# A change to a kernel

A Trainium2 kernel in raw Bass. Each change is traced through the code before it is run; then its result is given, and at the end why.

## The inputs

From the reference program:

~~~python
kernel_name = 'mk_decoder_postln_d1_seqx_r4_7a6b06'
~~~

The reference program's inputs, by name, type and shape:

~~~text
x: float32 [16, 256, 512]
ctx_2048: float32 [16, 256, 512]
L0_attn_Wq: float32 [512, 512]
L0_attn_Wk: float32 [512, 512]
L0_attn_Wv: float32 [512, 512]
L0_attn_Wo: float32 [512, 512]
L0_attn_lambda_q1: float32 [16]
L0_attn_lambda_k1: float32 [16]
L0_attn_lambda_q2: float32 [16]
L0_attn_lambda_k2: float32 [16]
L0_attn_subln_weight: float32 [32]
L0_xattn_Wq: float32 [256, 256]
L0_xattn_bq: float32 [256]
L0_xattn_Wk: float32 [256, 256]
L0_xattn_bk: float32 [256]
L0_xattn_Wv: float32 [256, 256]
L0_xattn_bv: float32 [256]
L0_xattn_Wo: float32 [256, 256]
L0_xattn_bo: float32 [256]
L0_ffn_W_up: float32 [2048, 512]
L0_ffn_W_gate: float32 [2048, 512]
L0_ffn_W_down: float32 [512, 2048]
~~~

## The kernel

This version passes the check below. Parts that the changes do not touch are left out, as marked.

~~~python
from contextlib import ExitStack
import concourse.bass as bass
from concourse import mybir
f32, f16, f8 = mybir.dt.float32, mybir.dt.float16, mybir.dt.float8e4
ALU, ACT, AX = mybir.AluOpType, mybir.ActivationFunctionType, mybir.AxisListType
P = 128
NB, T, D = 16, 256, 512
TB, KB = T // P, D // P
HEADS = 16
HD = D // HEADS // 2
NM = 2 * HEADS
CH = T
HC = CH // HEADS
E = 2048
EB = E // P
# ... lines 16 to 19 left out
W_UP = 256.0
P_SHIFT = 32.0
ROWS_A = 96
ROWS_B = 98
GROUPS = 8
GCOLS = 1024
CHUNK = 1024
# ... lines 27 to 71 stand in the diff
        for c in range(n + AV_LAG + 2):
            g = c // per + LOOK[st]
            if c < n:
                o.append(("S", st, c))
            o.extend(late.pop(c, []))
            if c < n and g < GROUPS:
                at = g * A_ITEMS[st] + (c % per) * share
                o.extend(("A", st, at + i) for i in range(share))
                if c % per == per - 1:
                    o.append(("TM", st, g))
                    late.setdefault(c + 1, []).append(("T", st, g))
# ... lines 83 to 90 stand in the diff
                if st == 1:
                    o.append(("AVE", 1, done))
                    if done % 4 == 3:
                        late.setdefault(c + 1, []).append(("R1", done // 4))
                        late.setdefault(c + 2, []).append(("R1N", done // 4))
                elif done % 4 == 3:
# ... lines 97 to 128 stand in the diff
assert len(B_ITEMS) % 2 == 0 and len(A_RING) % 2 == 0 and len(SUMS) % 2 == 0
LAST_IN_SLOT = {n: [s for s in B_ITEMS[n::2] if s[0] != "GAP"][-1] for n in range(2)}
# ... lines 131 to 139 stand in the diff
class Signal:
    def __init__(self, sem, keys, step=1, base=0):
        self.sem, self.step, self.keys, self.base = sem, step, list(keys), base
        self.place = {k: n + 1 for n, k in enumerate(self.keys)}
        assert len(self.place) == len(self.keys)
    def at(self, batch, key):
        return batch * (len(self.keys) * self.step) + (self.place[key] * self.step + self.base)
def decoder_kernel(nc, xT, x, ctx_in, wa, wx, w_ffn, sub_w, lam_in, b_qk, b_v, b_o, out):
    ctx = ExitStack()
    with ctx:
        def sb(name, shape, dt):
            return ctx.enter_context(nc.sbuf_tensor(name, shape, dt))
        def sem(name):
            return ctx.enter_context(nc.semaphore(name))
# ... lines 154 to 164 left out
        xr = area_act[:, 4096:5120].rearrange("p (b n) -> p b n", b=TB)
        x2 = area_act[:, 5120:6144].rearrange("p (b n) -> p b n", b=TB)
        attn = area_act[:, 6144:7168]
        work = area_act[:, 7168:8192]
# ... lines 169 to 175 left out
        act_h = sb("act_h", [P, 1024], f16)
        act_l = sb("act_l", [P, 1024], f16)
        ctx_h = sb("ctx_h", [P, 1024], f16)
        ctx_l = sb("ctx_l", [P, 1024], f16)
        qk_h = sb("qk_h", [P, 2048], f16)
        qk_l = sb("qk_l", [P, 2048], f16)
        sums = sb("sums", [P, 2, 1056], f32)
        v1 = sb("v1", [P, TB * HEADS, 65], f16)
        v2 = sb("v2", [P, KB * HEADS, 33], f16)
        fx_h = sb("fx_h", [P, 1024], f16)
        fx_l = sb("fx_l", [P, 1024], f16)
# ... lines 187 to 225 left out
        def bank_b(s):
            return ps_b[:, slot_b[s], :]
# ... lines 228 to 248 left out
        b_full = Signal(sem("b_full"), [s for s in B_ITEMS if s[0] not in FFN_KINDS and s[0] != "GAP"])
# ... lines 250 to 253 left out
        hi_done = Signal(sem("hi_done"), keys("XS", "CS", "QK", "VV", "V2", "K2", "AT", "X1", "Q2", "OT"))
        lo_done = Signal(sem("lo_done"), keys("XS", "CS", "QK", "VV", "V2", "K2", "AT", "X1", "Q2", "OT"))
        full_done = Signal(sem("full_done"), keys("V2", "K2", "Q2"))
        y_done = Signal(sem("y_done"), [("LN1",), ("LN2",)])
# ... lines 258 to 260 left out
        sub_dve = Signal(sem("sub_dve"), [s for s in keys("SUB") if not sub_on_pool(*s[1:])])
        max_split = Signal(sem("max_split"), keys("TM"))
        ms_done = Signal(sem("ms_done"), keys("R1"))
        rms_done = Signal(sem("rms_done"), keys("R1"))
        attn_done = Signal(sem("attn_done"), keys("R1N", "R2"))
        var_done = Signal(sem("var_done"), [("LN1",), ("LN2",)])
# ... lines 267 to 273 stand in the diff
        tanh_done = Signal(sem("tanh_done"), range(EB // 2))
        hid_done = Signal(sem("hid_done"), range(EB // 2))
        hid_hi = Signal(sem("hid_hi"), range(EB // 2))
        hid_lo = Signal(sem("hid_lo"), range(EB // 2))
        fy_done = Signal(sem("fy_done"), range(TB))
# ... lines 279 to 281 left out
        flink = Signal(sem("flink"), [(s, k) for s in FFN for k in range(LINKS.get(s[0], 0))])
        def cast_of(st, c):
            return (cast_act if cast_on_act(st, c) else cast_dve), ("CAST", st, c)
        def sub_of(st, c):
            return (sub_pool if sub_on_pool(st, c) else sub_dve), ("SUB", st, c)
# ... lines 287 to 301 stand in the diff
        def chunk_index(st, c):
            return c if st == 1 else CHUNKS[1] + c
        def chunk_before(st, c, n):
            i = chunk_index(st, c) - n
            if i < 0:
                i += len(chunks)
# ... lines 308 to 316 stand in the diff
                if s[0] not in FFN_KINDS:
                    attention(0, s)
            with eng.Fori(1, NB) as b:
                for s in ORDER:
                    if s[0] in FFN_KINDS:
                        feed_forward(b - 1, s)
                    else:
                        attention(b, s)
            for s in FFN:
                feed_forward(NB - 1, s)
        @block.sync
        def _(sp):
            sp.dma_start(raw[0], wa).then_inc(s_w[0], 16)
            sp.dma_start(raw[1][:, 0:2048], wx).then_inc(s_w[0], 16)
            sp.dma_start(sub_sb, sub_w).then_inc(s_const, 16)
            sp.dma_start(b_qk_sb, b_qk).then_inc(s_const, 16)
            sp.dma_start(b_o_sb, b_o).then_inc(s_const, 16)
            sp.dma_start(bv_row[:, :], b_v.partition_broadcast(P)).then_inc(s_const, 16)
            sp.dma_start(lam_sb[:, :], lam_in.partition_broadcast(P)).then_inc(s_const, 16)
            sp.dma_start(raw[2], w_ffn[2]).then_inc(s_w[3], 16)
            sp.wait_ge(s_set, 1)
            sp.dma_start(raw[0], w_ffn[0]).then_inc(s_w[1], 16)
            sp.wait_ge(s_set, 2)
            sp.dma_start(raw[1], w_ffn[1]).then_inc(s_w[2], 16)
# ... lines 341 to 347 stand in the diff
                elif s[0] == "LOADX":
                    wait_last(sp, norm_done, b, ("LN2",))
                    sp.dma_start(xr, x[b, :, :].rearrange("(k p) t -> p k t", p=P)).then_inc(x_in.sem, 16)
                elif s[0] == "QK":
                    i = s[1]
                    if i == 0:
                        wait_last(sp, b_full, b, ("S", 2, CHUNKS[2] - 1))
                        if isinstance(b, int):
                            sp.wait_ge(s_set_pool, 7)
                    sp.wait_ge(hi_done.sem, hi_done.at(b, s))
                    sp.wait_ge(lo_done.sem, lo_done.at(b, s))
                    for which, op in ((0, q_op), (1, k_op)):
                        for r, half in enumerate((qk_h, qk_l, qk_h, qk_l) if which == 0 else (qk_h, qk_l, qk_l, qk_h)):
                            src = half[:, i * 1024:(i + 1) * 1024].rearrange("p (c w t) -> p c w t", c=2, w=2)
                            sp.dma_start(op[16 * r:16 * r + 16, i * 4096:(i + 1) * 4096], src[:, :, which, :])\
                                .then_inc(ops1_in[i].sem, 16)
                elif s[0] == "Q2":
                    sp.wait_ge(hi_done.sem, hi_done.at(b, s))
                    sp.wait_ge(lo_done.sem, lo_done.at(b, s))
                    for r, half in enumerate((qk_h, qk_l, qk_h, qk_l)):
                        sp.dma_start(q_op[16 * r:16 * r + 16, :], half[:, 0:1024].rearrange("p (c t) -> p c t", c=2))\
                            .then_inc(ops2_in.sem, 16)
                elif s[0] == "AT":
                    sp.wait_ge(b_full.sem, b_full.at(b, ("S", 1, CHUNKS[1] - 1)))
                    for r, half in enumerate((ctx_h, ctx_l, ctx_l, ctx_h)):
                        sp.dma_start(k_op[16 * r:16 * r + 16, :], half[:, :].rearrange("p (c t) -> p c t", c=2))\
                            .then_inc(ops2_in.sem, 16)
                elif s[0] == "T":
                    st, g = s[1], s[2]
                    sp.wait_ge(a_free.sem, a_free.at(b, s))
                    sp.dma_start(q_op[96:98, g * GCOLS:(g + 1) * GCOLS], mrow[:, g % NG, :])\
                        .then_inc(max_in[g % NG].sem, 16)
            def feed_forward(b, s):
                if s[0] == "FN":
                    tb = s[1]
                    sp.wait_ge(f_out.sem, f_out.at(b, tb))
                    sp.dma_start(out[b, tb * P:(tb + 1) * P, :], x2[:, tb, :]).then_inc(stored.sem, 16)
            run(sp, attention, feed_forward)
            sp.wait_ge(stored.sem, stored.at(NB - 1, 1))
        @block.tensor
        def _(pe):
# ... lines 389 to 399 left out
            def b_slot(b, s):
                n, peeled, own = B_ITEMS.index(s), isinstance(b, int), s[0] in FFN_KINDS
                before = [t for t in B_ITEMS[n % 2:n:2] if t[0] != "GAP"]
                if peeled:
                    before = [t for t in before if (t[0] in FFN_KINDS) == own]
                if before:
                    signal, key = b_release(before[-1])
                    shift = (before[-1][0] not in FFN_KINDS) - (not own)
                    pe.wait_ge(signal.sem, signal.at(b + shift, key))
                elif own:
                    signal, key = b_release(LAST_IN_SLOT[n % 2])
                    pe.wait_ge(signal.sem, signal.at(b, key))
                else:
                    signal, key = b_release(LAST_IN_SLOT[n % 2])
                    wait_last(pe, signal, b, key)
            def a_slot(b, s):
                n = A_RING.index(s)
                if n >= 2:
                    pe.wait_ge(a_free.sem, a_free.at(b, A_RING[n - 2]))
                else:
# ... lines 420 to 429 stand in the diff
                        cb = 2 * s[1] + c
                        for w in range(2):
                            last = product(dst[:, c * 512 + w * 256:c * 512 + w * 256 + 256],
# ... lines 433 to 445 stand in the diff
                        last = product(dst[:, tb * 256:(tb + 1) * 256],
# ... lines 447 to 456 stand in the diff
                        last = product(dst[:, ob * 512:(ob + 1) * 512],
                                       lambda k: (wx_h[:, w, k, ob * P:(ob + 1) * P], wx_l[:, w, k, ob * P:(ob + 1) * P]),
                                       lambda k: (hi[:, k * D:(k + 1) * D], lo[:, k * D:(k + 1) * D]), TB)
                    last.then_inc(b_full.sem, 1)
                elif kind == "A":
# ... lines 462 to 478 left out
                elif kind == "T":
                    st, g = s[1], s[2]
                    a_slot(b, s)
                    pe.wait_ge(max_split.sem, max_split.at(b, ("TM", st, g)))
                    pe.transpose(bank_a(s).bitcast(f16)[0:16, 0:P], mhl[:, g % NG, :], ident16[:, :])\
                        .then_inc(a_full.sem, 1)
                elif kind == "S":
# ... lines 486 to 501 left out
                    last.then_inc(b_full.sem, 1)
                elif kind == "AV":
# ... lines 504 to 511 left out
                    if c == 0:
                        need = ("VV",) if st == 1 else ("V2",)
                        pe.wait_ge(hi_done.sem, hi_done.at(b, need))
                        pe.wait_ge(lo_done.sem, lo_done.at(b, need))
                    signal, key = cast_of(st, c)
                    pe.wait_ge(signal.sem, signal.at(b, key))
                    signal, key = sub_of(st, c)
                    pe.wait_ge(signal.sem, signal.at(b, key))
                    buf = chunk_index(st, c) % NPH
                    start = first
                    for j in range(2):
                        for tb in range(TB if st == 1 else KB):
                            for kb in range(TB if st == 1 else 1):
                                for part in (prob_hi, prob_lo):
                                    if st == 1:
                                        col, r = j * 512 + kb * T + tb * P, j * TB + tb
                                        rhs, width = v1[:, kb * HEADS + c, :], 65
                                    else:
                                        col, r = j * 512 + tb * P, ((c // 2) % 2) * KB + tb
                                        rhs, width = v2[:, (2 * (c % 2) + j) * HEADS + c // 2, :], 33
                                    last = pe.matmul(ps_v[:, r * width:(r + 1) * width], part[buf][:, col:col + P],
# ... lines 533 to 546 stand in the diff
                        last = product(dst[:, tb * 512:(tb + 1) * 512],
# ... lines 548 to 554 stand in the diff
                            last = pe.transpose(dst[:, cb * D + tb * P:cb * D + tb * P + P],
                                                attn[:, tb * CH + cb * P:tb * CH + cb * P + P], ident[:, :])
                    last.then_inc(b_full.sem, 1)
            def take_wait(dst):
# ... lines 559 to 565 stand in the diff
                    for k in range(KB):
                        for tb in range(TB):
# ... lines 568 to 574 stand in the diff
                        pe.wait_ge(fx_hi.sem, fx_hi.at(b, ("FT",)))
                    dst = bank_b(s)
                    take_wait(dst[:, 0:1])
                    for j in range(2):
                        e = 2 * s[1] + j
                        for w in range(2):
                            for k in range(KB):
                                for half in (fx_h, fx_l):
                                    last = pe.matmul(dst[:, (2 * j + w) * T:(2 * j + w + 1) * T],
                                                     w8[:, w, k * E + e * P:k * E + e * P + P],
                                                     half[:, k * T:(k + 1) * T],
                                                     start=k == 0 and half is fx_h, stop=k == KB - 1 and half is fx_l)
                    last.then_inc(f_full.sem, 1)
                elif kind == "DN":
                    tb, p = s[1], s[2]
                    n = EB // D_PARTS
                    if p == 0:
                        if tb == 1:
                            pe.wait_ge(fy_done.sem, fy_done.at(b, 0))
                        else:
                            pe.wait_ge(hid_hi.sem, hid_hi.at(b, EB // 2 - 1))
                            pe.wait_ge(hid_lo.sem, hid_lo.at(b, EB // 2 - 1))
# ... lines 597 to 606 left out
        def _(act):
            act.wait_ge(s_w[0], 32)
            act.wait_ge(s_const, 80)
            for w in range(4):
                src = raw[0][:, w * 2048:(w + 1) * 2048]
                dst = wa_h[:, w, :, :].rearrange("p k n -> p (k n)")
                if w == 3:
                    act.wait_ge(s_set_pool, 4)
                act.activation(dst, src, ACT.Copy, scale=sub_s if w == 3 else W_UP)
            act.activation(wx_h[:, :, :, :].rearrange("p w k n -> p (w k n)"), raw[1][:, 0:2048], ACT.Copy, scale=W_UP)\
                .then_inc(s_set_act, 1)
            act.wait_ge(s_set, 3)
            act.activation(lam2, lam2, ACT.Exp).then_inc(s_set_act, 1)
            def attention(b, s):
# ... lines 621 to 627 stand in the diff
                        wait_last(act, ops2_in, b, "x")
                        act.wait_ge(ctx_loaded.sem, ctx_loaded.at(b, "x"))
# ... lines 630 to 641 stand in the diff
                    act.activation(v2[:, :, 16:32], work.rearrange("p (h e) -> p h e", e=16), ACT.Copy)\
                        .then_inc(hi_done.sem, 1)
                elif kind in ("K2", "Q2"):
                    act.wait_ge(full_done.sem, full_done.at(b, s))
# ... lines 646 to 653 stand in the diff
                elif kind == "S":
                    st, c = s[1], s[2]
                    act.wait_ge(b_full.sem, b_full.at(b, s))
                    before, same = chunk_before(st, c, N32)
                    signal, key = sub_of(*before)
                    if same:
                        act.wait_ge(signal.sem, signal.at(b, key))
                    else:
                        wait_last(act, signal, b, key)
                    act.activation(prob32[chunk_index(st, c) % N32], bank_b(s), ACT.Exp, scale=SCALE)\
# ... lines 664 to 667 left out
                elif kind == "AVE":
# ... lines 669 to 677 left out
                    act.activation(sums[:, n % 2, (i % 4) * width:(i % 4 + 1) * width], ps_v[:, 0:width],
                                   ACT.Copy).then_inc(av_free.sem, 1)
            def cast_chunk(eng, b, st, c):
                eng.wait_ge(exp_done.sem, exp_done.at(b, ("S", st, c)))
                before, same = chunk_before(st, c, NPH)
                if same:
                    eng.wait_ge(av_full.sem, av_full.at(b, ("AV", *before)))
                else:
                    wait_last(eng, av_full, b, ("AV", *before))
                i = chunk_index(st, c)
# ... lines 688 to 698 stand in the diff
                elif s[0] == "UL":
                    e = s[1]
                    act.wait_ge(hid_done.sem, hid_done.at(b, e))
                    act.activation(hid_h[:, e * 512:(e + 1) * 512], hid32[:, e % 2, :, :].rearrange("p j t -> p (j t)"),
                                   ACT.Copy).then_inc(hid_hi.sem, 1)
            run(act, attention, feed_forward)
        @block.gpsimd
        def _(pool):
            pool.memset(small[:, 0:8], -0.5)
            pool.memset(ones, 1.0)
            pool.memset(v1[:, :, 64:65], 1.0).then_inc(stored.sem, 16)
# ... lines 710 to 717 left out
            pool.tensor_scalar(sub_s, sub_sb, W_UP * (1.0 - LAMBDA_INIT), None, ALU.mult).then_inc(s_set_pool, 1)
# ... lines 719 to 722 left out
            def attention(b, s):
                if s[0] == "SUB" and sub_on_pool(*s[1:]):
                    st, c = s[1], s[2]
                    signal, key = cast_of(st, c)
                    pool.wait_ge(signal.sem, signal.at(b, key))
                    i = chunk_index(st, c)
                    pool.tensor_tensor(prob_lo[i % NPH], prob32[i % N32], prob_hi[i % NPH], ALU.subtract)\
                        .then_inc(sub_pool.sem, 1)
                elif s[0] == "R1":
                    pool.wait_ge(ms_done.sem, ms_done.at(b, s))
                    pool.tensor_tensor(rrms[:, s[1] % 2, :], msq[:, :], neg_half, ALU.pow).then_inc(rms_done.sem, 1)
                elif s[0] == "LN1":
                    layer_power(b, s)
            def layer_power(b, s):
                pool.wait_ge(var_done.sem, var_done.at(b, s))
                pool.tensor_tensor(rstd[:, 0, :], var[:, 0, :], neg_half[:, 0:2], ALU.pow).then_inc(rstd_done.sem, 1)
# ... lines 739 to 748 left out
        def _(dve):
            steps = [0]
            def setup_step(ins):
                steps[0] += 1
                ins.then_inc(s_set, 1)
                dve.wait_ge(s_set, steps[0])
            dve.wait_ge(s_set_act, 1)
            for w in range(4):
                src = raw[0][:, w * 2048:(w + 1) * 2048]
                hi = wa_h[:, w, :, :].rearrange("p k n -> p (k n)")
                lo = wa_l[:, w, :, :].rearrange("p k n -> p (k n)")
# ... lines 760 to 768 left out
            def chained(ins):
                chain[0] += 1
                ins.then_inc(s_chain, 1)
# ... lines 772 to 793 left out
            def linked(b, s, k, ins, signal=None):
                signal = signal or link
                ins.then_inc(signal.sem, 1)
                dve.wait_ge(signal.sem, signal.at(b, (s, k)))
            def layer_norm(b, s, k0, src, part, blocks, signal, ready):
# ... lines 799 to 804 left out
                linked(b, s, k0 + 1, last, signal)
                dve.tensor_scalar(var[:, part, blocks[0]:blocks[-1] + 1], mv[:, part, blocks[0]:blocks[-1] + 1, 1],
                                  EPS, None, ALU.add).then_inc(ready.sem, 1)
            def attention(b, s):
                kind = s[0]
                if kind in ("XS", "CS", "AT", "OT", "X1", "K2", "Q2", "V2", "QK", "VV"):
                    n = lo_done.keys.index(s)
                    if n >= 1:
                        dve.wait_ge(lo_done.sem, lo_done.at(b, lo_done.keys[n - 1]))
# ... lines 814 to 829 stand in the diff
                    if kind == "XS":
                        ins = dve.tensor_tensor(act_l[:, :], attn, act_h[:, :], ALU.subtract)
                    elif kind == "CS":
# ... lines 833 to 842 stand in the diff
                                                ALU.subtract)
                    elif kind == "K2":
                        ins = dve.tensor_tensor(ctx_l[:, :], work, ctx_h[:, :], ALU.subtract)
# ... lines 846 to 852 stand in the diff
                    if kind == "X1":
                        dve.wait_ge(lo_done.sem, lo_done.at(b, s))
                        for tb in range(TB):
                            dve.tensor_scalar(xr[:, tb, :], xr[:, tb, :], b_o_sb[:, tb:tb + 1], None, ALU.add)
                elif kind == "A":
                    st, i = s[1], s[2]
                    g, n = divmod(i, A_ITEMS[st])
# ... lines 860 to 865 left out
                elif kind == "TM":
                    st, g = s[1], s[2]
                    dve.wait_ge(a_free.sem, a_free.at(b, ("A", st, (g + 1) * A_ITEMS[st] - 1)))
# ... lines 869 to 876 left out
                elif kind == "CAST" and not cast_on_act(*s[1:]):
                    st, c = s[1], s[2]
                    dve.wait_ge(exp_done.sem, exp_done.at(b, ("S", st, c)))
                    before, same = chunk_before(st, c, NPH)
                    if same:
                        dve.wait_ge(av_full.sem, av_full.at(b, ("AV", *before)))
                    else:
                        wait_last(dve, av_full, b, ("AV", *before))
                    i = chunk_index(st, c)
                    dve.tensor_copy(prob_hi[i % NPH], prob32[i % N32]).then_inc(cast_dve.sem, 1)
                elif kind == "SUB" and not sub_on_pool(*s[1:]):
                    st, c = s[1], s[2]
                    signal, key = cast_of(st, c)
                    dve.wait_ge(signal.sem, signal.at(b, key))
# ... lines 891 to 893 left out
                elif kind == "R1":
                    q = s[1]
                    if q == 0:
                        dve.wait_ge(lo_done.sem, lo_done.at(b, ("K2",)))
                    dve.wait_ge(av_free.sem, av_free.at(b, ("AVE", 1, 4 * q + 3)))
                    src = sums[:, SUMS.index(s) % 2, 0:1040].rearrange("p (r e) -> p r e", e=65)
# ... lines 900 to 904 left out
                    dve.tensor_tensor(avr, src[:, :, 0:32], src[:, :, 32:64], ALU.add).then_inc(sums_read.sem, 1)
# ... lines 906 to 908 left out
                    dst = attn_heads(q)
# ... lines 910 to 914 left out
                elif kind == "R1N":
                    q = s[1]
                    dve.wait_ge(rms_done.sem, rms_done.at(b, ("R1", q)))
                    dst = attn_heads(q)
                    dve.tensor_tensor(dst, dst, rrms[:, q % 2, :].rearrange("p (t h) -> p t h", t=TB).unsqueeze(3)
                                      .to_broadcast([P, TB, 4, 32]), ALU.mult).then_inc(attn_done.sem, 1)
                elif kind == "R2":
                    half = s[1]
                    if half == 0:
                        dve.wait_ge(lo_done.sem, lo_done.at(b, ("Q2",)))
# ... lines 925 to 927 left out
                    src = sums[:, SUMS.index(s) % 2, :].rearrange("p (r e) -> p r e", e=33)
                    r = rec[:, :]
                    linked(b, s, 0, dve.reciprocal(r, src[:, :, 32]))
                    dve.tensor_tensor(av.rearrange("p (r e) -> p r e", e=16), src[:, :, 0:16], src[:, :, 16:32], ALU.add)\
                        .then_inc(sums_read.sem, 1)
                    dve.wait_ge(sums_read.sem, sums_read.at(b, s))
                    dst = attn.rearrange("p (t h e) -> p t h e", t=KB, h=HEADS)[:, :, 8 * half:8 * half + 8, :]
                    dve.tensor_tensor(dst, av.rearrange("p (h t e) -> p t h e", h=8, t=KB),
                                      r.rearrange("p (h t) -> p t h", h=8).unsqueeze(3).to_broadcast([P, KB, 8, 16]),
                                      ALU.mult).then_inc(attn_done.sem, 1)
# ... lines 938 to 945 stand in the diff
                                                    scalar=1 / W_UP, in1=xr[:, tb, :], op0=ALU.mult, op1=ALU.add)
# ... lines 947 to 956 stand in the diff
                last.then_inc(norm_done.sem, 1)
            def attn_heads(q):
                return attn.rearrange("p (t h e) -> p t h e", t=TB, h=HEADS)[:, :, 4 * q:4 * q + 4, :]
            def feed_forward(b, s):
# ... lines 961 to 969 stand in the diff
                    if e >= 2:
                        dve.wait_ge(hid_lo.sem, hid_lo.at(b, e - 2))
                    linked(b, s, 0, dve.scalar_tensor_tensor(out=hid32[:, e % 2, :, :], in0=tanh_b[:, :, :], scalar=1.0,
                                                             in1=up_of(s), op0=ALU.add, op1=ALU.mult), flink)
                    dve.scalar_tensor_tensor(out=hid32[:, e % 2, :, :], in0=gate_of(s), scalar=1.0 / 16,
                                             in1=hid32[:, e % 2, :, :], op0=ALU.mult, op1=ALU.mult)\
                        .then_inc(hid_done.sem, 1)
                elif kind == "UL":
                    e = s[1]
                    dve.wait_ge(hid_hi.sem, hid_hi.at(b, e))
                    dve.tensor_tensor(hid_l[:, e * 512:(e + 1) * 512], hid32[:, e % 2, :, :].rearrange("p j t -> p (j t)"),
                                      hid_h[:, e * 512:(e + 1) * 512], ALU.subtract).then_inc(hid_lo.sem, 1)
# ... lines 982 to 988 left out
                elif kind == "FN":
                    tb = s[1]
                    dve.wait_ge(frstd_done.sem, frstd_done.at(b, tb))
                    dve.tensor_scalar(x2[:, tb, :], x2[:, tb, :], mv[:, 1, tb, 0:1], rstd[:, 1, tb:tb + 1],
                                      ALU.subtract, ALU.mult).then_inc(f_out.sem, 1)
            run(dve, attention, feed_forward)
def kernel(**inputs):
# ... lines 996 to 1029 left out
    args = [nc.dram_tensor(f"in_{k}", v.shape, f32, kind="ExternalInput").ap() for k, v in arrays.items()]
    args.append(nc.dram_tensor("out_0", (NB, T, D), f32, kind="ExternalOutput").ap())
# ... lines 1032 to 1034 left out
~~~

## The check

Each version is built for the chip and then run in the instruction-level simulator with its race detector on. The run must end, and the outputs must be finite and agree with the reference within bounds. A version can fail by a data race, a semaphore race, a deadlock, NaN or inf, wrong values, a read of memory that it has not written, or a refusal by the build. The simulator fills memory that was never written with NaN and refuses most reads of bytes that still belong to an earlier tile. The race detector takes semaphore waits and drains, with what follows from them, as order. Queue order serves between TensorE's matmuls and transposes, except in the row-tile case below; on another engine it does not order a compute instruction's write after an earlier compute instruction's read, whatever the distance. It also counts as data races, when nothing orders them, two engines on one PSUM bank and 32-partition quadrant, reads included; two matmuls from different row tiles of one tiling mode into one bank and quadrant; and two Pool instructions in which different Q7 cores both read or both write the same 16 partitions, the cores being counted from each operand's start partition. A wait on an engine's compute instruction covers its earlier compute instructions. Most reads of SBUF or PSUM bytes last written under another tensor's name are refused, padding included.

## Change 1, to the kernel above

~~~diff
--- before.py
+++ after.py
@@ -27,45 +27,41 @@
 A_ITEMS = {1: NM // GROUPS, 2: HEADS * KB // GROUPS}
 CHUNKS = {1: NM // 2, 2: HEADS * 2}
 PER_GROUP = {s: CHUNKS[s] // GROUPS for s in (1, 2)}
+FILLS = {1: {17: 1, 19: 1}, 2: {3: 1, 8: 1, 13: 1, 18: 1, 23: 1, 28: 1, 34: 1}}
 LOOK = {1: 3, 2: 2}
 NG = 4
 N32, NPH = 4, 4
 AV_LAG = 3
 D_PARTS = 4
-def ffn_steps():
-    steps = [("LN2",), ("FT",)]
+def product_of(s):
+    return (s[0] + "P", *s[1:])
+def ffn_units():
+    out = [[("LN2",)], [("LN2N",)], [("FTP",)], [("FT",)]]
     for e in range(EB // 2):
-        steps.append(("UG", e))
-        if e >= 1:
-            steps.append(("UL", e - 1))
-    steps.append(("UL", EB // 2 - 1))
+        out.append([("UGP", e)])
+        out.append([("UG", e)] + ([("UL", e - 1)] if e >= 1 else []))
+    out[-1].append(("UL", EB // 2 - 1))
     for tb in range(TB):
         for p in range(D_PARTS):
-            steps.append(("DN", tb, p))
+            out.append([("DN", tb, p)])
             if tb == 1 and p == 1:
-                steps.append(("FN", 0))
-        steps.append(("FV", tb))
-    steps.append(("FN", 1))
-    return steps
-FFN = ffn_steps()
-def units(steps):
-    out = []
-    for s in steps:
-        if s[0] in ("LN2", "FT", "UG", "DN"):
-            out.append([])
-        out[-1].append(s)
+                out[-1].append(("FN", 0))
+        out[-1].append(("FV", tb))
+    out[-1].append(("FN", 1))
     return out
+FFN = [s for u in ffn_units() for s in u]
 def batch_order():
-    o, left = [], units(FFN)
-    def fill(n=1):
-        for _ in range(min(n, len(left))):
+    o, left = [], ffn_units()
+    def ffn(n=1):
+        for _ in range(n):
             o.extend(left.pop(0))
-    def attention(st, before, every):
-        for g in range(LOOK[st]):
-            o.extend(("A", st, g * A_ITEMS[st] + i) for i in range(A_ITEMS[st]))
-            o.append(("TM", st, g))
-            fill(before[g])
-            o.append(("T", st, g))
+    def group(st, g, between):
+        o.extend(("A", st, g * A_ITEMS[st] + i) for i in range(A_ITEMS[st]))
+        o.append(("TM", st, g))
+        for s in between:
+            o.append(s) if isinstance(s, tuple) else ffn(s)
+        o.append(("T", st, g))
+    def attention(st, fills):
         n, per = CHUNKS[st], PER_GROUP[st]
         share = A_ITEMS[st] // per
         late = {}
@@ -83,8 +79,7 @@
             if 1 <= c <= n:
                 o.append(("CAST", st, c - 1))
                 o.append(("SUB", st, c - 1))
-            if c in every:
-                fill()
+            ffn(fills.get(c, 0))
             done = c - AV_LAG
             if 0 <= done < n:
                 o.append(("AV", st, done))
@@ -97,32 +92,42 @@
                     o.append(("AVE", 2, done // 4))
                     if done % 16 == 15:
                         late.setdefault(c + 1, []).append(("R2", done // 16))
-        if late:
-            fill()
-        for k in sorted(late):
-            o.extend(late[k])
-    o += [("LOAD",), ("CS",), ("V2",), ("XS",)]
-    fill()
-    o += [("LOADX",), ("QK", 0), ("K2",), ("QK", 1)]
-    fill()
-    o += [("VV",)]
-    fill(1)
-    attention(1, (1, 0, 0), (6, 12))
-    o.append(("AT",))
-    fill(1)
-    o.append(("OP",))
+    o.extend([("LOAD",), ("CS",), ("V2P",), ("XS",)])
+    ffn()
+    o.extend([("QKP", 0), ("V2",)])
+    ffn()
+    o.extend([("LOADX",), ("QKP", 1), ("QK", 0), ("VVP",), ("QK", 1)])
+    group(1, 0, [("K2P",), ("VV",)])
+    ffn()
+    group(1, 1, [("K2",), 1])
+    ffn()
+    if LOOK[1] > 2:
+        group(1, 2, [])
+    ffn()
+    attention(1, FILLS[1])
+    o.extend([("ATP",), ("AT",)])
+    ffn()
+    o.append(("OPP",))
+    ffn(1)
     o.append(("LN1",))
-    fill(2)
-    o.append(("X1",))
-    o.append(("Q2",))
-    fill(1)
-    attention(2, (1, 0), (4, 8, 12, 16, 20, 24, 28, 31))
-    o += [("OT",), ("GAP",), ("OP2",)]
-    assert not left, left
+    ffn(1)
+    o.append(("LN1N",))
+    ffn(2)
+    o.extend([("X1",), ("Q2P",), ("Q2",)])
+    ffn(3)
+    group(2, 0, [2])
+    for g in range(1, LOOK[2]):
+        group(2, g, [1])
+    attention(2, FILLS[2])
+    o.extend([("OTP",), ("OT",)])
+    ffn(len(left))
+    o.append(("OP2P",))
     return o
 ORDER = batch_order()
 FFN_KINDS = {s[0] for s in FFN}
-B_ITEMS = [s for s in ORDER if s[0] in ("QK", "VV", "V2", "K2", "S", "AT", "OP", "Q2", "OT", "OP2", "FT", "UG", "GAP")]
+B_ITEMS = [s for s in ORDER if s[0][-1] == "P" or s[0] == "S"]
+if len(B_ITEMS) % 2:
+    B_ITEMS.insert(B_ITEMS.index(("OP2P",)), ("GAP",))
 A_RING = [s for s in ORDER if s[0] in ("A", "T")]
 AV_RING = [s for s in ORDER if s[0] == "AVE"]
 SUMS = [("R1", q) for q in range(4)] + [("R2", h) for h in range(2)]
@@ -131,9 +136,9 @@
 assert all(s[0] not in FFN_KINDS for s in LAST_IN_SLOT.values())
 LINKS = {"TM": 1, "R1": 6, "R2": 1, "LN1": 2, "LN2": 2, "UG": 1, "FV": 2}
 def cast_on_act(st, c):
-    return True
+    return c < 10 if st == 1 else c % 4 != 1
 def sub_on_pool(st, c):
-    return c % 4 != 3
+    return c % 4 != 3 if c < (10 if st == 1 else 24) else c % 2 == 0
 def sums_item(ave):
     _, st, i = ave
     return ("R1", i // 4) if st == 1 else ("R2", i // 4)
@@ -267,7 +272,7 @@
         rstd_done = Signal(sem("rstd_done"), [("LN1",), ("LN2",)])
         norm_done = Signal(sem("norm_done"), [("LN1",), ("LN2",)])
         link = Signal(sem("link"), [(s, k) for s in ORDER if s[0] not in FFN_KINDS for k in range(LINKS.get(s[0], 0))])
-        f_full = Signal(sem("f_full"), [s for s in FFN if s[0] in ("FT", "UG")])
+        f_full = Signal(sem("f_full"), [s for s in FFN if s[0] in ("FTP", "UGP")])
         down_full = Signal(sem("down_full"), range(TB))
         fx_hi = Signal(sem("fx_hi"), [("FT",)])
         fx_lo = Signal(sem("fx_lo"), [("FT",)])
@@ -287,15 +292,16 @@
         def b_release(s):
             if s[0] == "S":
                 return exp_done, s
-            if s[0] in ("V2", "K2", "Q2"):
-                return full_done, s
-            if s[0] in ("OP", "OP2"):
-                return y_done, ("LN1",) if s[0] == "OP" else ("LN2",)
-            if s[0] == "FT":
-                return fx_lo, s
-            if s[0] == "UG":
-                return hid_done, s[1]
-            return lo_done, s
+            taken = (s[0][:-1], *s[1:])
+            if taken[0] in ("V2", "K2", "Q2"):
+                return full_done, taken
+            if taken[0] in ("OP", "OP2"):
+                return y_done, ("LN1",) if taken[0] == "OP" else ("LN2",)
+            if taken[0] == "FT":
+                return fx_lo, taken
+            if taken[0] == "UG":
+                return hid_done, taken[1]
+            return lo_done, taken
         def wait_last(eng, signal, batch, key):
             if not isinstance(batch, int) or batch > 0:
                 eng.wait_ge(signal.sem, signal.at(batch - 1, key))
@@ -308,9 +314,9 @@
                 return (chunks[i][1], chunks[i][2]), False
             return (chunks[i][1], chunks[i][2]), True
         def up_of(s):
-            return bank_b(s).rearrange("p (j w t) -> p j w t", j=2, w=2)[:, :, 0, :]
+            return bank_b(product_of(s)).rearrange("p (j w t) -> p j w t", j=2, w=2)[:, :, 0, :]
         def gate_of(s):
-            return bank_b(s).rearrange("p (j w t) -> p j w t", j=2, w=2)[:, :, 1, :]
+            return bank_b(product_of(s)).rearrange("p (j w t) -> p j w t", j=2, w=2)[:, :, 1, :]
         block = ctx.enter_context(nc.Block())
         def run(eng, attention, feed_forward):
             for s in ORDER:
@@ -341,7 +347,7 @@
             sp.wait_ge(s_set, 5)
             def attention(b, s):
                 if s[0] == "LOAD":
-                    wait_last(sp, b_full, b, ("OT",))
+                    wait_last(sp, b_full, b, ("OTP",))
                     sp.dma_start(attn.rearrange("p (k t) -> p k t", k=KB), xT[b, :, :, :]).then_inc(xt_in.sem, 16)
                     sp.dma_start(work.rearrange("p (k t) -> p k t", k=TB),
                                  ctx_in[b, :, :].rearrange("(k p) t -> p k t", p=P)).then_inc(ctx_loaded.sem, 16)
@@ -420,10 +426,10 @@
                     wait_last(pe, a_free, b, A_RING[n - 2])
             def attention(b, s):
                 kind = s[0]
-                if kind in ("QK", "VV", "V2", "K2", "AT", "OP", "Q2", "OT", "OP2", "S"):
+                if kind[-1] == "P" or kind == "S":
                     b_slot(b, s)
                     dst = bank_b(s)
-                if kind == "QK":
+                if kind == "QKP":
                     pe.wait_ge(lo_done.sem, lo_done.at(b, ("XS",)))
                     pe.wait_ge(hi_done.sem, hi_done.at(b, ("XS",)))
                     for c in range(2):
@@ -433,13 +439,13 @@
                                            lambda k: (wa_h[:, w, k, cb * P:(cb + 1) * P], wa_l[:, w, k, cb * P:(cb + 1) * P]),
                                            lambda k: (act_h[:, k * T:(k + 1) * T], act_l[:, k * T:(k + 1) * T]), KB)
                     last.then_inc(b_full.sem, 1)
-                elif kind == "VV":
+                elif kind == "VVP":
                     for tb in range(TB):
                         last = product(dst[:, tb * 512:(tb + 1) * 512],
                                        lambda k: (act_h[:, k * T + tb * P:k * T + tb * P + P], act_l[:, k * T + tb * P:k * T + tb * P + P]),
                                        lambda k: (wa_h[:, 2, k, :], wa_l[:, 2, k, :]), KB)
                     last.then_inc(b_full.sem, 1)
-                elif kind == "V2":
+                elif kind == "V2P":
                     pe.wait_ge(lo_done.sem, lo_done.at(b, ("CS",)))
                     pe.wait_ge(hi_done.sem, hi_done.at(b, ("CS",)))
                     for tb in range(KB):
@@ -447,10 +453,10 @@
                                        lambda k: (ctx_h[:, k * D + tb * P:k * D + tb * P + P], ctx_l[:, k * D + tb * P:k * D + tb * P + P]),
                                        lambda k: (wx_h[:, 2, k, :], wx_l[:, 2, k, :]), TB)
                     last.then_inc(b_full.sem, 1)
-                elif kind in ("K2", "Q2", "OP2"):
-                    w, hi, lo = {"K2": (1, ctx_h, ctx_l), "Q2": (0, act_h, act_l), "OP2": (3, act_h, act_l)}[kind]
-                    if kind != "K2":
-                        src = ("X1",) if kind == "Q2" else ("OT",)
+                elif kind in ("K2P", "Q2P", "OP2P"):
+                    w, hi, lo = {"K2P": (1, ctx_h, ctx_l), "Q2P": (0, act_h, act_l), "OP2P": (3, act_h, act_l)}[kind]
+                    if kind != "K2P":
+                        src = ("X1",) if kind == "Q2P" else ("OT",)
                         pe.wait_ge(lo_done.sem, lo_done.at(b, src))
                         pe.wait_ge(hi_done.sem, hi_done.at(b, src))
                     for ob in range(TB):
@@ -533,14 +539,14 @@
                                                      rhs, start=start, stop=True, skip_group_check=True)
                                     start = False
                     last.then_inc(av_full.sem, 1)
-                elif kind == "AT":
+                elif kind == "ATP":
                     pe.wait_ge(attn_done.sem, attn_done.at(b, ("R1N", 3)))
                     for cb in range(KB):
                         for tb in range(TB):
                             last = pe.transpose(dst[:, cb * T + tb * P:cb * T + tb * P + P],
                                                 attn[:, tb * D + cb * P:tb * D + cb * P + P], ident[:, :])
                     last.then_inc(b_full.sem, 1)
-                elif kind == "OP":
+                elif kind == "OPP":
                     pe.wait_ge(lo_done.sem, lo_done.at(b, ("AT",)))
                     pe.wait_ge(hi_done.sem, hi_done.at(b, ("AT",)))
                     for tb in range(TB):
@@ -548,7 +554,7 @@
                                        lambda k: (act_h[:, k * T + tb * P:k * T + tb * P + P], act_l[:, k * T + tb * P:k * T + tb * P + P]),
                                        lambda k: (wa_h[:, 3, k, :], wa_l[:, 3, k, :]), KB)
                     last.then_inc(b_full.sem, 1)
-                elif kind == "OT":
+                elif kind == "OTP":
                     pe.wait_ge(attn_done.sem, attn_done.at(b, ("R2", 1)))
                     for cb in range(TB):
                         for tb in range(KB):
@@ -559,7 +565,7 @@
                 pe.matmul(dst, ident16[:, :], ident16[:, 0:1], start=True, stop=True)
             def feed_forward(b, s):
                 kind = s[0]
-                if kind == "FT":
+                if kind == "FTP":
                     b_slot(b, s)
                     pe.wait_ge(norm_done.sem, norm_done.at(b, ("LN2",)))
                     dst = bank_b(s)
@@ -568,7 +574,7 @@
                             last = pe.transpose(dst[:, k * T + tb * P:k * T + tb * P + P],
                                                 x2[:, tb, k * P:(k + 1) * P], ident[:, :])
                     last.then_inc(f_full.sem, 1)
-                elif kind == "UG":
+                elif kind == "UGP":
                     b_slot(b, s)
                     if s[1] == 0:
                         pe.wait_ge(fx_lo.sem, fx_lo.at(b, ("FT",)))
@@ -621,7 +627,7 @@
                 kind = s[0]
                 if kind in ("XS", "CS"):
                     if kind == "XS":
-                        wait_last(act, b_full, b, ("OP2",))
+                        wait_last(act, b_full, b, ("OP2P",))
                         act.wait_ge(xt_in.sem, xt_in.at(b, "x"))
                         dst, src = act_h, attn
                     else:
@@ -630,12 +636,12 @@
                         dst, src = ctx_h, work
                     act.activation(dst[:, :], src, ACT.Copy).then_inc(hi_done.sem, 1)
                 elif kind == "QK":
-                    act.wait_ge(b_full.sem, b_full.at(b, s))
-                    act.activation(qk_h[:, s[1] * 1024:(s[1] + 1) * 1024], bank_b(s), ACT.Copy, scale=1 / W_UP)\
+                    act.wait_ge(b_full.sem, b_full.at(b, product_of(s)))
+                    act.activation(qk_h[:, s[1] * 1024:(s[1] + 1) * 1024], bank_b(product_of(s)), ACT.Copy, scale=1 / W_UP)\
                         .then_inc(hi_done.sem, 1)
                 elif kind == "VV":
-                    act.wait_ge(b_full.sem, b_full.at(b, s))
-                    act.activation(v1[:, :, 32:64], bank_b(s).rearrange("p (h e) -> p h e", e=32), ACT.Copy,
+                    act.wait_ge(b_full.sem, b_full.at(b, product_of(s)))
+                    act.activation(v1[:, :, 32:64], bank_b(product_of(s)).rearrange("p (h e) -> p h e", e=32), ACT.Copy,
                                    scale=1 / W_UP).then_inc(hi_done.sem, 1)
                 elif kind == "V2":
                     act.wait_ge(full_done.sem, full_done.at(b, s))
@@ -646,8 +652,8 @@
                     dst = ctx_h[:, :] if kind == "K2" else qk_h[:, 0:1024]
                     act.activation(dst, work, ACT.Copy).then_inc(hi_done.sem, 1)
                 elif kind in ("AT", "OT"):
-                    act.wait_ge(b_full.sem, b_full.at(b, s))
-                    act.activation(act_h[:, :], bank_b(s), ACT.Copy).then_inc(hi_done.sem, 1)
+                    act.wait_ge(b_full.sem, b_full.at(b, product_of(s)))
+                    act.activation(act_h[:, :], bank_b(product_of(s)), ACT.Copy).then_inc(hi_done.sem, 1)
                 elif kind == "X1":
                     act.wait_ge(norm_done.sem, norm_done.at(b, ("LN1",)))
                     act.activation(act_h[:, :], xr.rearrange("p b n -> p (b n)"), ACT.Copy).then_inc(hi_done.sem, 1)
@@ -688,11 +694,11 @@
                 return eng.activation(prob_hi[i % NPH], prob32[i % N32], ACT.Copy)
             def feed_forward(b, s):
                 if s[0] == "FT":
-                    act.wait_ge(f_full.sem, f_full.at(b, s))
-                    act.activation(fx_h[:, :], bank_b(s), ACT.Copy).then_inc(fx_hi.sem, 1)
+                    act.wait_ge(f_full.sem, f_full.at(b, product_of(s)))
+                    act.activation(fx_h[:, :], bank_b(product_of(s)), ACT.Copy).then_inc(fx_hi.sem, 1)
                 elif s[0] == "UG":
                     e = s[1]
-                    act.wait_ge(f_full.sem, f_full.at(b, s))
+                    act.wait_ge(f_full.sem, f_full.at(b, product_of(s)))
                     if e >= 1:
                         act.wait_ge(hid_done.sem, hid_done.at(b, e - 1))
                     act.activation(tanh_b[:, :, :], up_of(s), ACT.Tanh, scale=half_sc[:, 0:1]).then_inc(tanh_done.sem, 1)
@@ -814,16 +820,16 @@
                     else:
                         wait_last(dve, lo_done, b, lo_done.keys[-1])
                     if kind in ("K2", "Q2"):
-                        dve.wait_ge(b_full.sem, b_full.at(b, s))
+                        dve.wait_ge(b_full.sem, b_full.at(b, product_of(s)))
                         for ob in range(TB):
                             i = ob + (TB if kind == "K2" else 0)
-                            last = dve.tensor_scalar(work[:, ob * 512:(ob + 1) * 512], bank_b(s)[:, ob * 512:(ob + 1) * 512],
+                            last = dve.tensor_scalar(work[:, ob * 512:(ob + 1) * 512], bank_b(product_of(s))[:, ob * 512:(ob + 1) * 512],
                                                      1 / W_UP, b_qk_sb[:, i:i + 1], ALU.mult, ALU.add)
                         last.then_inc(full_done.sem, 1)
                     elif kind == "V2":
-                        dve.wait_ge(b_full.sem, b_full.at(b, s))
+                        dve.wait_ge(b_full.sem, b_full.at(b, product_of(s)))
                         dve.scalar_tensor_tensor(
-                            out=work.rearrange("p (k n) -> p k n", k=KB), in0=bank_b(s).rearrange("p (k n) -> p k n", k=KB),
+                            out=work.rearrange("p (k n) -> p k n", k=KB), in0=bank_b(product_of(s)).rearrange("p (k n) -> p k n", k=KB),
                             scalar=1 / W_UP, in1=bv_row[:, :].unsqueeze(1).to_broadcast([P, KB, CH]),
                             op0=ALU.mult, op1=ALU.add).then_inc(full_done.sem, 1)
                     dve.wait_ge(hi_done.sem, hi_done.at(b, s))
@@ -833,10 +839,10 @@
                         ins = dve.tensor_tensor(ctx_l[:, :], work, ctx_h[:, :], ALU.subtract)
                     elif kind == "QK":
                         cols = slice(s[1] * 1024, (s[1] + 1) * 1024)
-                        ins = dve.scalar_tensor_tensor(out=qk_l[:, cols], in0=bank_b(s), scalar=1 / W_UP,
+                        ins = dve.scalar_tensor_tensor(out=qk_l[:, cols], in0=bank_b(product_of(s)), scalar=1 / W_UP,
                                                        in1=qk_h[:, cols], op0=ALU.mult, op1=ALU.subtract)
                     elif kind == "VV":
-                        ins = dve.scalar_tensor_tensor(out=v1[:, :, 0:32], in0=bank_b(s).rearrange("p (h e) -> p h e", e=32),
+                        ins = dve.scalar_tensor_tensor(out=v1[:, :, 0:32], in0=bank_b(product_of(s)).rearrange("p (h e) -> p h e", e=32),
                                                        scalar=1 / W_UP, in1=v1[:, :, 32:64], op0=ALU.mult, op1=ALU.subtract)
                     elif kind == "V2":
                         ins = dve.tensor_tensor(v2[:, :, 0:16], work.rearrange("p (h e) -> p h e", e=16), v2[:, :, 16:32],
@@ -846,7 +852,7 @@
                     elif kind == "Q2":
                         ins = dve.tensor_tensor(qk_l[:, 0:1024], work, qk_h[:, 0:1024], ALU.subtract)
                     elif kind in ("AT", "OT"):
-                        ins = dve.tensor_tensor(act_l[:, :], bank_b(s), act_h[:, :], ALU.subtract)
+                        ins = dve.tensor_tensor(act_l[:, :], bank_b(product_of(s)), act_h[:, :], ALU.subtract)
                     else:
                         ins = dve.tensor_tensor(act_l[:, :], xr.rearrange("p b n -> p (b n)"), act_h[:, :], ALU.subtract)
                     ins.then_inc(lo_done.sem, 1)
@@ -938,8 +944,10 @@
                 elif kind == "LN1":
                     dve.wait_ge(x_in.sem, x_in.at(b, "x"))
                     block_norm(b, s)
+                elif kind == "LN1N":
+                    block_scale(b, s)
             def block_norm(b, s):
-                item, signal = (("OP",), link) if s[0] == "LN1" else (("OP2",), flink)
+                item, signal = (("OPP",), link) if s[0] == "LN1" else (("OP2P",), flink)
                 dve.wait_ge(b_full.sem, b_full.at(b, item))
                 for tb in range(TB):
                     last = dve.scalar_tensor_tensor(out=xr[:, tb, :], in0=bank_b(item)[:, tb * 512:(tb + 1) * 512],
@@ -947,10 +955,11 @@
                 last.then_inc(y_done.sem, 1)
                 dve.wait_ge(y_done.sem, y_done.at(b, s))
                 layer_norm(b, s, 0, xr, 0, (0, 1), signal, var_done)
-                dve.wait_ge(rstd_done.sem, rstd_done.at(b, s))
-                if s[0] == "LN2":
+            def block_scale(b, s):
+                dve.wait_ge(rstd_done.sem, rstd_done.at(b, (s[0][:-1],)))
+                if s[0] == "LN2N":
                     wait_last(dve, stored, b, 1)
-                dst = xr if s[0] == "LN1" else x2
+                dst = xr if s[0] == "LN1N" else x2
                 for tb in range(TB):
                     last = dve.tensor_scalar(dst[:, tb, :], xr[:, tb, :], mv[:, 0, tb, 0:1], rstd[:, 0, tb:tb + 1],
                                              ALU.subtract, ALU.mult)
@@ -961,9 +970,11 @@
                 kind = s[0]
                 if kind == "LN2":
                     block_norm(b, s)
+                elif kind == "LN2N":
+                    block_scale(b, s)
                 elif kind == "FT":
                     dve.wait_ge(fx_hi.sem, fx_hi.at(b, s))
-                    dve.tensor_tensor(fx_l[:, :], bank_b(s), fx_h[:, :], ALU.subtract).then_inc(fx_lo.sem, 1)
+                    dve.tensor_tensor(fx_l[:, :], bank_b(product_of(s)), fx_h[:, :], ALU.subtract).then_inc(fx_lo.sem, 1)
                 elif kind == "UG":
                     e = s[1]
                     dve.wait_ge(tanh_done.sem, tanh_done.at(b, e))
~~~

### Trace

1. Hunks in order.
- Scheduling: new `FILLS`, `product_of`, `ffn_units` and `group`. Most products split into a "…P" item (TensorE) and a taking item (ACT/DVE). LN1/LN2 split into norm and "…N". `B_ITEMS` is rebuilt, with GAP inserted for parity.
- `cast_on_act`, `sub_on_pool`: chunks redistributed over ACT, DVE and Pool.
- `f_full` keys become FTP/UGP; `b_release` strips the P; `up_of`/`gate_of` use the P item's bank.
- SP LOAD waits on OTP. PE branches are renamed.
- ACT and DVE wait on and read `product_of(s)`.
- `block_norm` is cut in two; `block_scale` is added for LN1N/LN2N.

2. Units. `ffn_units` gives 0 LN2, 1 LN2N, 2 FTP, 3 FT, then `out.append([("UGP", e)])` at 4+2e and UG e at 5+2e. So UGP0=4, UG0=5, UGP7=18 and UG7 (with UL6, UL7)=19. DN takes 20..27, giving 28 in all.

3. Pops by hand. Before `attention(1, FILLS[1])`: after XS unit 0, after V2 unit 1, after group(1,0) unit 2, inside group(1,1) unit 3, then 4 and 5 around group(1,2). `FILLS[1]` gives 6 at c=17 and 7 at c=19; the range is 16+3+2=21, so both are reached. After AT 8, after OPP 9, after LN1 10, after LN1N 11 and 12. `ffn(3)` gives 13, 14, 15. `group(2, 0, [2])` gives 16, 17. `for g in range(1, LOOK[2])` with LOOK 2 runs once with `[1]`, giving 18. `FILLS[2]` gives 19 at c=3, 20..24 at 8, 13, 18, 23, 28, and 25 at 34. The range is 37, so 34 is reached. `ffn(len(left))` takes 26 and 27. Nothing is lost and nothing is popped from an empty list.

4. Late items: R1N 3 is queued at c=18+2=20, inside range 21; R2 1 at c=34+1=35, inside 37. Removing the leftover flush loses no item.

5. B_ITEMS count: V2P, QKP×2, VVP, K2P, FTP, UGP×8, ATP, OPP, Q2P, OTP, OP2P = 19, plus S 16+32 = 67. This is odd, so GAP goes before OP2P and the total is 68. OP2P has index 67 (slot 1), OTP 65, S(2,31) 64. `LAST_IN_SLOT` = {0: S(2,31), 1: OP2P}; neither is an FFN kind, so the assert holds.

6. Question: is each slot's previous holder taken before the next product needs the slot?
Indices: V2P 0, QKP0 1, QKP1 2, VVP 3, K2P 4, FTP 5, UGP0 6, S(1,0..15) 7..22, UGP1 23, ATP 24, UGP2 25, OPP 26, UGP3 27, UGP4 28, Q2P 29, UGP5 30, UGP6 31, UGP7 32, S(2,0) 33, S(2,1) 34.
- QKP0 waits on y_done LN2; LN2 is unit 0, placed before it.
- QKP1 waits on full_done V2, placed before. VVP waits on lo_done QK0, before. K2P waits on QK1, before.
- FTP waits on VV, before. UGP0 waits on K2, before.
- S(1,0) waits on fx_lo FT, before. S(1,1) waits on hid_done 0; UG0 is unit 5, before.
- UGP2 waits on hid_done 1: UG1 at c=19, before. UGP3 waits on hid_done 2, before. UGP4 waits on y_done LN1, before. Q2P waits on hid_done 3: UG3 is unit 11, before. UGP5 waits on hid_done 4, before. UGP6 waits on full_done Q2, before. UGP7 waits on hid_done 5, before.
- S(2,0) waits on hid_done 6: unit 17, before.
- S(2,1), index 34, slot 0: the previous holder is index 32, UGP7, released by `return hid_done, taken[1]`, i.e. hid_done 7. UG7 is unit 19, emitted at c=3 of attention 2, after S(2,1) at c=1. The order is inverted here.

7. Follow the inversion in a loop trip, b=1. On PE, `if kind[-1] == "P" or kind == "S": b_slot(b, s)` runs first for S(2,1). `peeled` is false because b is a loop variable. `shift = 0 - 1 = -1`, so `pe.wait_ge(signal.sem, signal.at(b + shift, key))` waits for hid_done of FFN batch 0, key 7. With 8 keys and step 1 that is value 8. Increments before it come from UG0..UG6, so 7 are available.

8. Who gives the eighth? The second DVE `scalar_tensor_tensor` of UG7, after `dve.wait_ge(tanh_done.sem, tanh_done.at(b, e))`. The tanh is ACT's UG7 item. ACT walks the same ORDER, in which S(2,1), S(2,2) and S(2,3) come before UG7. Its S item does `act.wait_ge(b_full.sem, b_full.at(b, s))` for S(2,1). That b_full comes from PE's last matmul of S(2,1), which is behind the wait of step 7.
The cycle is: PE waits on DVE UG7, DVE on ACT's tanh, ACT on PE's S(2,1). The Trainium skill says ACT and VectorE queues are strict FIFO and that only LDWEIGHTS is pulled ahead on TensorE, so no engine steps over its wait.

9. Could another increment satisfy one of these waits? The printed ACT code reaches UG only through `feed_forward` in `run`, and hid_done is incremented only in DVE's UG. b_full counts PE items in order, with value batch*len+place, so no earlier item reaches S(2,1)'s value. Nothing breaks the cycle. Lines 486 to 501 (the S product) are left out, but `b_slot` precedes them in print.

10. Does the peeled trip b=0 hide it? There `before` is filtered to own kind: S(2,1)'s previous holder becomes an attention item and no FFN runs, so batch 0 ends. NB=16, so Fori(1, 16) enters b=1 and stops there.

11. Remaining places. The moved V2 writes `work` after DVE has passed the lo_done waits for CS and XS and the hi_done waits inside them, so ACT's read of `work` in CS is over. K2 writes `work` after DVE's own wait on hi_done V2; closed. LOADX overwrites `xr` after norm_done LN2 of the last batch, now signalled by LN2N's last instruction, after both of its reads; closed.
`rstd[:, 0]`: Pool's LN1 write waits on var_done LN1, a DVE instruction after LN2N, and a wait on an engine's compute instruction covers its earlier compute instructions; closed.
DVE casts: the branch waits on exp_done and the earlier AV. SUB waits on `cast_of`, which names cast_dve. The key definition is in left-out lines 258 to 260 and is not guessed at.
GAP is absent from ORDER, so no engine meets it. P items reach ACT and DVE, but no printed branch there names them.

12. Weighing: no operand became illegal and no space grew. No earlier race was found in b=0 or in b=1 up to S(2,1). The blocked ring slot does not depend on timing: every schedule arrives at it in the first loop trip. The forecast is a hang, with PE, ACT and DVE waiting on each other around UG7 and S(2,1).

Verdict before the run: it deadlocks (chance of passing: 3 in 100).

### Result

The version deadlocked.

~~~text
DeadlockException: Deadlock detected!
simulate(): machine quiescent with 11 timeline(s) still parked — deadlock:
  Core 0: PE waits for DVE, DVE waits for PE.
  The program has branches, so an instruction said to be still to come may never run.
  Core 0: PE is stuck at I-3328 (Matmult, kernel.py:505): hid_done (Sem150) is 7 and must be >= 8. DVE I-7070 (TensorScalarPtr, kernel.py:985) adds 1 on each pass of its loop, and DVE is stuck in that loop at I-7629; 15 more instructions would add to it.
  Core 0: DVE is stuck at I-7629 (TensorReduce, kernel.py:871): a_full (Sem122) is 172 and must be >= 173. PE I-2088 (Matmult, kernel.py:477) adds 1 on each pass of its loop, and PE is stuck in that loop at I-3328; 111 more instructions would add to it.
  Core 0: ACT is stuck at I-5610 (RegisterAlu, just before kernel.py:669): b_full (Sem124) is 83 and must be >= 84. PE I-1937 (Matmult, kernel.py:404) adds 1 on each pass of its loop, and PE is stuck in that loop at I-3328; 57 more instructions would add to it.
  Core 0: SP is stuck at I-247 (DMACopy, kernel.py:384): a_free (Sem123) is 172 and must be >= 179. DVE I-6967 (TensorReduce, kernel.py:
~~~

## Trying a fix

Steps 6 to 8 found this fault. PE's hid_done 7 of 8 is S(2,1) awaiting UG7; ACT's b_full 84 is 58+26, S(2,1) itself; DVE's a_full 173 is 112+61, the first A at c=1. The `3: 1` entry of `FILLS[2]` places UG7 too late.

~~~diff
--- before.py
+++ after.py
@@ -28,5 +28,5 @@
 CHUNKS = {1: NM // 2, 2: HEADS * 2}
 PER_GROUP = {s: CHUNKS[s] // GROUPS for s in (1, 2)}
-FILLS = {1: {17: 1, 19: 1}, 2: {3: 1, 8: 1, 13: 1, 18: 1, 23: 1, 28: 1, 34: 1}}
+FILLS = {1: {17: 1, 19: 1}, 2: {0: 1, 8: 1, 13: 1, 18: 1, 23: 1, 28: 1, 34: 1}}
 LOOK = {1: 3, 2: 2}
 NG = 4
~~~

Unit 19 now follows S(2,0) and precedes S(2,1). UGP7 is already issued, so ACT and DVE can finish UG7 and raise hid_done to 8. The seven fills stay seven, units 20 to 27 keep their places, and the order in B_ITEMS and its parity are unchanged. The loop beyond S(2,1) has not yet run with FFN work, so a hidden fault in the DN steps or left-out lines remains the main risk. Chance of passing: 88 in 100.

The patched version passed the check.

The run confirms the cure; the patched version was not run on a chip. `UG 7` now precedes S(2,1) in `ORDER`, so the slot's release is reachable. The product still stands in its own item; what is given up is the later place of `UG 7` among the first stage-2 chunks. Mending `group(2, g, [1])` to pop two units would also put it early enough, but was not run. The cause credits step 8 whole, yet "DVE on ACT's tanh" is false: DVE parks on `a_full`.

## Why change 1 failed

Each engine walks `ORDER`, and `b_slot` makes PE wait for the slot's release before it issues the next holder. So the engines that carry out the releasing step must reach it without waiting for anything that PE issues behind that wait. Placing the step before the next holder in `ORDER` gives this if PE has already issued all that the step needs. Here it stood behind S(2,1) and the A items of c=1, on which ACT and DVE wait first. Before the change, one `UG` item held both the product and its taking, so no later product could come between them. The Trainium skill's page "TensorE: Matmul & The Clock Gate" has DVE and ACT as strict FIFO and matmuls in program order, so a chip would hang too.

The trace in hindsight. The trace's forecast was right. Steps 6 and 7 decided it, and both hold.

Step 8 is false in "DVE on ACT's tanh". DVE parks earlier, at the first A item of c=1, whose product PE would issue only after S(2,1). The message's cycle is PE and DVE alone, with ACT parked beside it. Step 12's "PE, ACT and DVE waiting on each other" repeats that error. The ACT path would also block, but DVE does not get that far.

The result settles step 10: batch 0 passed and b=1 stopped. Step 11's doubt about the `cast_dve` keys rested on left-out lines; the patched version keeps the same cast split and passes.

To carry over. When a change reorders a shared issue list that also fixes a slot ring, recompute each item's predecessor in its slot and check that the step releasing it stands earlier in the list, in the steady loop trip as well as the peeled one. If it stands later, it is safe only where no engine that it needs waits before it on work behind the blocked wait. Then find where each engine parks first, since a nearer wait may close the cycle.
